# A change to a kernel

A Trainium2 kernel in raw Bass. Each change is traced through the code before it is run; then its result is given, and at the end why.

## The inputs

From the reference program:

~~~python
kernel_name = 'mk_perceiver_d1_seqx_r4_9c0083'
~~~

The reference program's inputs, by name, type and shape:

~~~text
x: float32 [2, 256, 256]
ctx_1024: float32 [2, 4096, 256]
L0_xattn_w_q: float32 [256, 1024]
L0_xattn_w_k: float32 [256, 1024]
L0_xattn_w_v: float32 [256, 1024]
L0_xattn_w_o: float32 [1024, 256]
L0_attn_Wq: float32 [256, 1024]
L0_attn_Wkv: float32 [256, 2048]
L0_attn_Wo: float32 [1024, 256]
L0_attn_pre_proj: float32 [16, 16]
L0_attn_post_proj: float32 [16, 16]
L0_attn_mem_k: float32 [16, 16, 64]
L0_attn_mem_v: float32 [16, 16, 64]
L0_ffn_w_gate: float32 [768, 256]
L0_ffn_w_up: float32 [768, 256]
L0_ffn_w_down: float32 [256, 768]
~~~

## The kernel

This version passes the check below. Parts that the changes do not touch are left out, as marked.

~~~python
from contextlib import ExitStack
import concourse.bass as bass
from concourse import mybir
F32 = mybir.dt.float32
F32R = mybir.dt.float32r
ALU = mybir.AluOpType
ACT = mybir.ActivationFunctionType
X = mybir.AxisListType.X
P = 128
BATCH, SEQ, D = 2, 256, 256
CTX = 4096
HEADS, DH = 16, 64
INNER = HEADS * DH
TOK_TILES = BATCH * SEQ // P
QT = SEQ // P
DC = D // P
PAIRS = HEADS // 2
SCALE = DH ** -0.5
# ... lines 19 to 28 left out
def wait_past(eng, sem, value):
    if not isinstance(value, int) or value > 0:
        eng.wait_ge(sem, value)
# ... lines 32 to 52 left out
def cross_attention(nc, x, ctx_in, w_q, w_k, w_v, w_o, x_res, ident):
    CHUNK = 512
    STEPS = CTX // CHUNK
    KT = CHUNK // P
    LOAD = 4
    LOADS = CTX // P // LOAD
    HALF = CTX // P // 2
    PAIR = 2 * DH
    V_TILES = HALF // STEPS
    A, B = 0, 1
    with ExitStack() as stack:
# ... lines 64 to 67 left out
        k_split = r.sbuf("k_split", [P, 2, CTX], F32R)
# ... lines 69 to 77 left out
        xnT = r.sbuf("xnT", [P, DC, BATCH * SEQ])
# ... lines 79 to 84 left out
        wq_pair = r.sbuf("wq_pair", [P, DC, 2 * DH])
# ... lines 86 to 89 left out
        k_staged_b = [prob_sum[DH:P, B, n * CHUNK:(n + 1) * CHUNK] for n in range(2)]
        recip = prob_sum[:, A, 2 * SEQ:3 * SEQ]
        outT = r.sbuf("outT", [P, SEQ])
        ones = r.sbuf("ones", [P, DH])
        scores = [r.psum("scores_a", [P, 2, CHUNK]), r.psum("scores_b", [P, 2, CHUNK])]
        k_ps = [r.psum("k_ps0", [P, CHUNK]), r.psum("k_ps1", [P, CHUNK])]
        v_ps = r.psum("v_ps", [P, CHUNK])
        out_ps = r.psum("out_ps", [P, CHUNK])
        flat_scores = [s[:, :, :].rearrange("p a b -> p (a b)") for s in scores]
        x_loaded = r.sem("x_loaded")
        SLOTS = 1 + len(more_rows)
        ctx_loaded = [r.sem(f"ctx_loaded{slot}") for slot in range(SLOTS)]
        w_loaded = r.sem("w_loaded")
        wo_loaded = r.sem("wo_loaded")
        ones_a = r.sem("ones_a")
        ident_made = r.sem("ident_made")
        consts_ready = r.sem("consts_ready")
        norm_chain = r.sem("norm_chain")
        inverse_std = r.sem("inverse_std")
        xT_made = r.sem("xT_made")
        xT_copied = r.sem("xT_copied")
        ctxT_made = r.sem("ctxT_made")
        ctx_high = r.sem("ctx_high")
        ctx_low = r.sem("ctx_low")
        w_high = r.sem("w_high")
        w_low = r.sem("w_low")
        wq_copied = r.sem("wq_copied")
        q_made = r.sem("q_made")
        q_high = r.sem("q_high")
        q_low = r.sem("q_low")
        k_made = r.sem("k_made")
        k_high = r.sem("k_high")
        k_staged = r.sem("k_staged")
        k_low = [r.sem("k_low_a"), r.sem("k_low_b")]
        k_copied = r.sem("k_copied")
        v_made = r.sem("v_made")
        v_copied = r.sem("v_copied")
        pre_made = r.sem("pre_made")
        max_done = r.sem("max_done")
        max_chain = r.sem("max_chain")
        maxT_made = r.sem("maxT_made")
        max_ready = r.sem("max_ready")
        scores_made = r.sem("scores_made")
        exp_done = r.sem("exp_done")
        sum_done = r.sem("sum_done")
        fold_done = r.sem("fold_done")
        pv_done = r.sem("pv_done")
        den_made = r.sem("den_made")
        recip_done = r.sem("recip_done")
        outT_ready = r.sem("outT_ready")
        y_made = r.sem("y_made")
        y_added = r.sem("y_added")
        def v_before(b, i):
            return b * (PAIRS + 1) * STEPS + (0 if is_first(i) else (i + 1) * STEPS)
        def v_pieces(b, i, parity, j):
            for_next = not (isinstance(i, int) and i == PAIRS - 1)
            if is_first(i):
                return [(2 * j, parity, for_next), (2 * j + 1, 1 - parity, False)]
            return [(j, parity, for_next)]
        def v_bank(m):
            return (out_ps, v_ps)[m % 2]
        def slot_of(n):
            slots = [m % SLOTS if m < LOADS else 0 for m in range(n + 1)]
            return slots[n], slots[:n].count(slots[n])
        def rows_of(n):
            slot = slot_of(n)[0]
            return ctx_rows[:, :, :] if slot == 0 else more_rows[slot - 1]
        def load_before(n):
# ... lines 158 to 168 stand in the diff
            act.wait_ge(ctxT_made, n + 1)
            for c, bank in enumerate(context_banks(n)):
                act.activation(ctxT_hi[:, c, n % LOADS * CHUNK:(n % LOADS + 1) * CHUNK], bank, ACT.Copy
                               ).then_inc(ctx_high, 1)
        def context_low(dve, n):
            keys = slice(n % LOADS * CHUNK, (n % LOADS + 1) * CHUNK)
            for c, bank in enumerate(context_banks(n)):
                dve.wait_ge(ctx_high, DC * n + c + 1)
                dve.tensor_tensor(ctxT_lo[:, c, keys], bank, ctxT_hi[:, c, keys].bitcast(F32), ALU.subtract
                                  ).then_inc(ctx_low, 1)
        def next_group(b, i, j):
            last_pair = isinstance(i, int) and i == PAIRS - 1 and b < BATCH - 1
# ... lines 181 to 186 stand in the diff
        ctx_tiles = ctx_in.rearrange("b (p t) d -> b p t d", p=P)
        block = stack.enter_context(nc.Block())
        @block.sync
        def _(sp):
            def load_weights(i):
                widths = (PAIR, PAIR, PAIR if isinstance(i, int) and i == PAIRS - 1 else 2 * PAIR)
                for n, (w, width) in enumerate(zip((w_q, w_k, w_v), widths)):
                    sp.dma_start(w_raw[:, :, n * PAIR:n * PAIR + width],
                                 w[:, bass.ds(i * PAIR, width)].rearrange("(c p) n -> p c n", p=P)
                                 ).then_inc(w_loaded, 16)
            sp.dma_start(x_res[:, :, :], x_tiles).then_inc(x_loaded, 16)
            for b in range(BATCH):
                for n in range(b * LOADS, (b + 1) * LOADS):
                    slot, before = slot_of(n)
                    if before > 0:
                        sp.wait_ge(ctxT_made, load_before(n) + 1)
                    tiles = slice(n % LOADS * LOAD, (n % LOADS + 1) * LOAD)
                    sp.dma_start(rows_of(n), ctx_tiles[b, :, tiles, :]).then_inc(ctx_loaded[slot], 16)
                    if n == SLOTS - 1:
                        load_weights(0)
                def body(it, b, i, parity):
                    wait_past(sp, w_low, it)
                    wait_past(sp, wq_copied, it)
                    if not is_first(it):
                        load_weights(i)
                    wait_past(sp, y_made, it)
                    sp.dma_start(wo_pair[:, :], w_o[bass.ds(i * P, P), :]).then_inc(wo_loaded, 16)
                pairs_of_batch(sp, b, body)
        @block.gpsimd
        def _(pool):
            pool.memset(ident[:, :], 0.0).then_inc(ident_made, 1)
            pool.wait_ge(ident_made, 1)
            pool.affine_select(out=ident[:, :], in_=ident[:, :], compare_op=ALU.not_equal, fill=1.0, base=0,
                               pattern=[[-1, P]], channel_multiplier=1).then_inc(ident_made, 1)
            pool.memset(ones[:, :], 1.0).then_inc(consts_ready, 1)
            pool.memset(neg_max[:, :, :], 0.0).then_inc(consts_ready, 1)
            invert_std(pool, moments, power, norm_chain, inverse_std)
            pool.wait_ge(norm_chain, NORMALISED)
            pool.memset(k_ones[DH:P, A, :].bitcast(F32), 0.0).then_inc(consts_ready, 1)
            pool.wait_ge(consts_ready, 3)
            pool.memset(k_ones[0:DH, B, :].bitcast(F32), 0.0).then_inc(consts_ready, 1)
            pool.wait_ge(consts_ready, 4)
            pool.memset(k_ones[0:1, B, :].bitcast(F32), 1.0).then_inc(consts_ready, 1)
            def body(it, b, i, parity):
                pool.wait_ge(w_high, it + 1)
                pool.tensor_tensor(w_lo[:, :, :], w_raw[:, :, PAIR:], w_hi[:, :, :].bitcast(F32),
                                   ALU.subtract).then_inc(w_low, 1)
                pool.wait_ge(w_low, it + 1)
                for j in range(STEPS):
                    keys = slice(j * CHUNK, (j + 1) * CHUNK)
                    pool.wait_ge(k_staged, STEPS * it + j + 1)
                    pool.wait_ge(k_high, 2 * (STEPS * it + j) + 2)
                    pool.tensor_tensor(k_split[0:DH, B, keys], k_staged_b[j % 2], k_split[DH:P, B, keys].bitcast(F32),
                                       ALU.subtract).then_inc(k_low[B], 1)
                pool.wait_ge(k_low[B], STEPS * (it + 1))
            pool.wait_ge(consts_ready, 5)
            for b in range(BATCH):
                pairs_of_batch(pool, b, body)
        @block.scalar
        def _(act):
            def split_weights(it, b, i):
                act.wait_ge(w_loaded, 48 * it + 48)
                wait_past(act, v_made, v_before(b, i))
                act.activation(w_hi[:, :, :], w_raw[:, :, PAIR:], ACT.Copy).then_inc(w_high, 1)
                act.activation(wq_pair[:, :, :], w_raw[:, :, 0:PAIR], ACT.Copy).then_inc(wq_copied, 1)
            def copy_v(b, i, parity, j):
                for m, half, for_next in v_pieces(b, i, parity, j):
                    act.wait_ge(v_made, v_before(b, i) + m + 1)
                    src = v_bank(m)[:, :].rearrange("p (t d) -> p t d", t=V_TILES)
                    tiles = slice(j * V_TILES, (j + 1) * V_TILES)
                    if for_next:
# ... lines 258 to 281 stand in the diff
                        act.activation(k_ones[0:DH, A, keys], k_split[0:DH, A, keys].bitcast(F32), ACT.Copy
                                       ).then_inc(k_copied, 1)
                        act.activation(k_ones[DH:P, B, keys], k_split[DH:P, B, keys].bitcast(F32), ACT.Copy
                                       ).then_inc(k_copied, 1)
                    if j > 3:
                        copy_v(b, i, parity, j - 4)
                copy_v(b, i, parity, STEPS - 3)
                copy_v(b, i, parity, STEPS - 2)
                act.wait_ge(maxT_made, it + 1)
                act.activation(q_low_max[DH:P, A, :], k_ps[0][DH:P, 0:SEQ], ACT.Copy).then_inc(max_ready, 1)
                for j in range(STEPS):
                    for h in (A, B):
                        n = 2 * (STEPS * it + j) + h
                        act.wait_ge(scores_made, n + 1)
                        if j >= 2 or not is_first(it):
                            act.wait_ge(sum_done, n - 3)
                            act.wait_ge(pv_done, STEPS * it + j - 1)
                        act.activation(probs[:, j % 2, h, :], flat_scores[h], ACT.Exp, scale=SCALE
# ... lines 300 to 307 stand in the diff
                if b == 0:
                    for n in range(LOADS):
                        context_high(act, n)
                        if n == LOADS - 3:
                            split_weights(0, 0, 0)
                    act.wait_ge(consts_ready, 5)
                    act.activation(k_ones[DH:DH + 1, A, :], ones[DH:DH + 1, 0:1].to_broadcast([1, CTX]), ACT.Copy
                                   ).then_inc(ones_a, 1)
                pairs_of_batch(act, b, body)
        @block.vector
        def _(dve):
            dve.wait_ge(x_loaded, 16)
            normalise_rows(dve, x_res, xn, stats, moments, norm_chain, inverse_std)
            def divide(before):
                dve.wait_ge(den_made, before + 1)
                dve.reciprocal(recip, out_ps[:, 0:SEQ]).then_inc(recip_done, 1)
                dve.wait_ge(recip_done, before + 1)
                wait_past(dve, y_made, before)
                dve.tensor_tensor(outT[:, :], out_ps[:, SEQ:2 * SEQ], recip, ALU.mult).then_inc(outT_ready, 1)
            def add_output(before, b):
                dve.wait_ge(y_made, before + 1)
                dst = x_res[:, b * QT:(b + 1) * QT, :]
                dve.tensor_tensor(dst, dst, out_ps[:, :].rearrange("p (t d) -> p t d", t=QT), ALU.add
                                  ).then_inc(y_added, 1)
            def body(it, b, i, parity):
                def low_queries():
                    dve.wait_ge(q_high, 4 * it + 4)
                    dve.tensor_tensor(q_low_max[0:DH, A, :], v_ps[0:DH, 0:SEQ], q_twice[0:DH, A, :].bitcast(F32),
# ... lines 336 to 343 stand in the diff
                        n = STEPS * it + j
                        ps = k_ps[j % 2]
                        dve.wait_ge(k_high, 2 * n + 1)
# ... lines 347 to 353 stand in the diff
                            dve.tensor_reduce(step_max[:, :, 1 - h, j - 1], scores[h][:, :, :], X, ALU.max
# ... lines 355 to 360 stand in the diff
                if is_first(it):
                    dve.wait_ge(consts_ready, 2)
                dve.tensor_scalar(neg_max[:, :, 0:P:DH], row_max[:, :, :], -1.0, None, ALU.mult
                                  ).then_inc(max_chain, 1)
                dve.wait_ge(maxT_made, it + 1)
                dve.tensor_copy(q_low_max[0:DH, B, :], k_ps[0][0:DH, 0:SEQ]).then_inc(max_ready, 1)
                for j in range(STEPS):
                    for h in (A, B):
                        n = 2 * (STEPS * it + j) + h
                        dve.wait_ge(exp_done, n + 1)
                        if j == 0:
                            dve.tensor_copy(prob_sum[:, h, :], probs[:, 0, h, :]).then_inc(sum_done, 1)
                        else:
                            dve.wait_ge(sum_done, n - 1)
                            dve.tensor_tensor(prob_sum[:, h, :], prob_sum[:, h, :], probs[:, j % 2, h, :], ALU.add
                                              ).then_inc(sum_done, 1)
                    if next_group(b, i, j) is not None:
                        context_low(dve, next_group(b, i, j))
                dve.wait_ge(sum_done, 2 * STEPS * (it + 1))
                half = KT * SEQ // 2
                dve.tensor_tensor(prob_sum[:, :, 0:half], prob_sum[:, :, 0:half], prob_sum[:, :, half:2 * half],
                                  ALU.add).then_inc(fold_done, 1)
                dve.wait_ge(fold_done, 2 * it + 1)
                dve.tensor_tensor(prob_sum[:, :, 0:SEQ], prob_sum[:, :, 0:SEQ], prob_sum[:, :, SEQ:2 * SEQ],
                                  ALU.add).then_inc(fold_done, 1)
                if next_group(b, i, STEPS) is not None:
                    context_low(dve, next_group(b, i, STEPS))
            for b in range(BATCH):
                for n in range(LOADS if b == 0 else 0):
                    context_low(dve, n)
                    if n == 3:
                        for c in range(DC):
                            dve.wait_ge(xT_made, c + 1)
                            dve.tensor_copy(xnT[:, c, :], k_ps[c][:, :]).then_inc(xT_copied, 1)
                pairs_of_batch(dve, b, body)
            divide(BATCH * PAIRS - 1)
            add_output(BATCH * PAIRS - 1, BATCH - 1)
        @block.tensor
        def _(pe):
            mm = pe.matmul
            pe.wait_ge(ident_made, 2)
            def transpose_context(n):
                slot, before = slot_of(n)
                pe.wait_ge(ctx_loaded[slot], 16 * (before + 1))
                if n >= LOADS:
                    pe.wait_ge(ctx_low, DC * n)
                elif n >= 2:
                    pe.wait_ge(ctx_low, DC * (n - 1))
                for t in range(LOAD):
                    for c in range(DC):
                        last = pe.transpose(context_banks(n)[c][:, t * P:(t + 1) * P],
                                            rows_of(n)[:, t, c * P:(c + 1) * P], ident[:, :])
                last.then_inc(ctxT_made, 1)
            def transpose_x():
                pe.wait_ge(norm_chain, NORMALISED)
                for c in range(DC):
                    for t in range(TOK_TILES):
                        last = pe.transpose(k_ps[c][:, t * P:(t + 1) * P], xn[:, t, c * P:(c + 1) * P], ident[:, :])
                    last.then_inc(xT_made, 1)
            def project_q(it, b):
                pe.wait_ge(wq_copied, it + 1)
                for c in range(DC):
                    last = mm(v_ps[:, 0:SEQ], wq_pair[:, c, :], xnT[:, c, b * SEQ:(b + 1) * SEQ],
                              start=(c == 0), stop=(c == DC - 1))
                last.then_inc(q_made, 1)
            def passes_of():
                return [(w, s, c) for w, s in ((w_hi, ctxT_lo), (w_lo, ctxT_hi), (w_hi, ctxT_hi)) for c in range(DC)]
            def project_k(it, j):
                passes = passes_of()
                for n, (w, s, c) in enumerate(passes):
                    last = mm(k_ps[j % 2][:, :], w[:, c, 0:PAIR], s[:, c, j * CHUNK:(j + 1) * CHUNK],
                              start=(n == 0), stop=(n == len(passes) - 1))
                last.then_inc(k_made, 1)
            def project_v(it, b, i, parity, j, tiles=None):
                passes = passes_of()
                pieces = v_pieces(b, i, parity, j)
                todo = [(piece, t) for piece in pieces for t in range(V_TILES)]
                if tiles is not None:
                    todo = todo[len(todo) // 2:] if tiles else todo[:len(todo) // 2]
                for (m, half, for_next), t in todo:
                    if t == 0 and m == 0:
                        wait_past(pe, y_added, it)
                    elif t == 0 and m == 1:
                        pe.wait_ge(q_low, 2 * it + 2)
                    elif t == 0:
                        pe.wait_ge(v_copied, v_before(b, i) + m - 1)
                    width = 2 * PAIR if for_next else PAIR
                    tile = half * HALF + j * V_TILES + t
                    for n, (w, s, c) in enumerate(passes):
                        last = mm(v_bank(m)[:, t * 2 * PAIR:t * 2 * PAIR + width], s[:, c, tile * P:(tile + 1) * P],
                                  w[:, c, PAIR:PAIR + width], start=(n == 0), stop=(n == len(passes) - 1))
                    if t == V_TILES - 1:
                        last.then_inc(v_made, 1)
            def scores_for_max(it, j):
                keys = slice(j * CHUNK, (j + 1) * CHUNK)
                for h in (A, B):
                    pe.wait_ge(k_low[h], STEPS * it + j + 1)
                    if j > 0:
                        pe.wait_ge(max_done, 2 * (STEPS * it + j - 1) + h + 1)
                    else:
                        wait_past(pe, exp_done, 2 * STEPS * it)
                    for qt in range(QT):
                        last = mm(scores[h][:, qt, :], q_twice[:, h, qt * P:(qt + 1) * P], k_split[:, h, keys],
                                  start=True, stop=True)
                    last.then_inc(pre_made, 1)
            def scores_by_keys(it, j, h):
                if j > 0:
                    pe.wait_ge(exp_done, 2 * (STEPS * it + j - 1) + h + 1)
                for t in range(KT):
                    keys = slice((j * KT + t) * P, (j * KT + t + 1) * P)
                    out = flat_scores[h][:, t * SEQ:(t + 1) * SEQ]
                    mm(out, k_split[:, h, keys], q_twice[:, h, :], start=True, stop=False)
                    last = mm(out, k_ones[:, h, keys], q_low_max[:, h, :], start=False, stop=True)
                last.then_inc(scores_made, 1)
            def product_with_v(it, b, i, parity, j):
                if j == 0:
                    pe.wait_ge(v_copied, v_before(b, i) + len(v_pieces(b, i, parity, 0)) * STEPS)
                pe.wait_ge(exp_done, 2 * (STEPS * it + j) + 2)
                for t in range(KT):
                    half, tile = (j * KT + t) // HALF, (j * KT + t) % HALF
                    v = v_near[:, tile, :] if half == parity else v_far[:, 1 - parity, tile, :]
                    for h in (A, B):
                        last = mm(out_ps[h * DH:(h + 1) * DH, SEQ:2 * SEQ], v[:, h * DH:(h + 1) * DH],
                                  probs[:, j % 2, h, t * SEQ:(t + 1) * SEQ],
                                  start=(j == 0 and t == 0), stop=(j == STEPS - 1 and t == KT - 1))
                last.then_inc(pv_done, 1)
            def sum_over_keys(it):
                pe.wait_ge(fold_done, 2 * it + 2)
                for h in (A, B):
                    last = mm(out_ps[h * DH:(h + 1) * DH, 0:SEQ], ones[:, :], prob_sum[:, h, 0:SEQ],
                              start=True, stop=True)
                last.then_inc(den_made, 1)
            def project_output(it):
                pe.wait_ge(outT_ready, it + 1)
                pe.wait_ge(wo_loaded, 16 * (it + 1))
                for qt in range(QT):
                    last = mm(out_ps[:, qt * D:(qt + 1) * D], outT[:, qt * P:(qt + 1) * P], wo_pair[:, :],
# ... lines 498 to 520 stand in the diff
                project_v(it, b, i, parity, STEPS - 4)
                scores_for_max(it, STEPS - 1)
                project_v(it, b, i, parity, STEPS - 3)
                project_v(it, b, i, parity, STEPS - 2)
                if is_first(it):
                    pe.wait_ge(consts_ready, 5)
                    pe.wait_ge(ones_a, 1)
                pe.wait_ge(max_chain, 2 * it + 2)
                for qt in range(QT):
                    last = pe.transpose(k_ps[0][:, qt * P:(qt + 1) * P], neg_max[:, qt, :], ident[:, :])
                last.then_inc(maxT_made, 1)
                project_v(it, b, i, parity, STEPS - 1, tiles=0)
                pe.wait_ge(q_low, 2 * it + 2)
                pe.wait_ge(max_ready, 2 * it + 2)
                pe.wait_ge(k_copied, 2 * STEPS * (it + 1))
                for j in range(STEPS):
                    for h in (A, B):
                        scores_by_keys(it, j, h)
                    if j == 0:
                        project_v(it, b, i, parity, STEPS - 1, tiles=1)
                    if j > 0:
# ... lines 542 to 547 stand in the diff
            for b in range(BATCH):
                for n in range(LOADS if b == 0 else 0):
                    transpose_context(n)
                    if n == 2:
                        transpose_x()
                if b == 0:
                    pe.wait_ge(xT_copied, DC)
                pairs_of_batch(pe, b, body)
            sum_over_keys(BATCH * PAIRS - 1)
            project_output(BATCH * PAIRS - 1)
MEM = 16
KEYS = MEM + SEQ
ROWS = P // HEADS
GPS = 2
STEP_ROWS = GPS * ROWS
SA_STEPS = SEQ // STEP_ROWS
RING = 3
LOW = -3.0e38
PADDED = MEM + SEQ
SECOND = P // STEP_ROWS - 1
TAIL = KEYS - 2 * P
TAIL_ROWS = 32
FF = 768
FC = FF // P
BLOCK = 32
NB = FF * D // P // BLOCK
W_MAX = 2.0 ** 3 - 1.0
ROUND = 1.5 * 2.0 ** 23
TINY = 1e-12
WT_BANKS = FF * D // P // 512
GATE, UP, DOWN = range(3)
W_OPS = 9
W_PARTS = 6
def load_ffn_weight(sp, dst, w, loaded):
    sp.dma_start(dst.rearrange("p (t i) -> p t i", t=w.shape[0] // P),
                 w.rearrange("(t p) i -> p t i", p=P)).then_inc(loaded, 16)
def quantise_weight(dve, part, w, scales, chain, done):
    blocks = [P, NB, BLOCK]
    w = w.rearrange("p (b k) -> p b k", k=BLOCK)
    top, bottom, scale, inverse = (scales[:, n, :] for n in range(4))
    if part == 0:
        dve.tensor_reduce(top, w, X, ALU.max).then_inc(chain, 1)
    elif part == 1:
        dve.tensor_reduce(bottom, w, X, ALU.min).then_inc(chain, 1)
    elif part == 2:
        dve.wait_ge(chain, done + 2)
        dve.scalar_tensor_tensor(top, bottom, -1.0, top, ALU.mult, ALU.max).then_inc(chain, 1)
        dve.wait_ge(chain, done + 3)
        dve.tensor_scalar(scale, top, 1.0 / W_MAX, TINY, ALU.mult, ALU.max).then_inc(chain, 1)
        dve.wait_ge(chain, done + 4)
        dve.reciprocal(inverse, scale).then_inc(chain, 1)
    elif part == 3:
        dve.wait_ge(chain, done + 5)
        dve.tensor_tensor(w, w, inverse.unsqueeze(2).to_broadcast(blocks), ALU.mult).then_inc(chain, 1)
    elif part == 4:
        dve.wait_ge(chain, done + 6)
        dve.tensor_scalar(w, w, ROUND, ROUND, ALU.add, ALU.subtract).then_inc(chain, 1)
        dve.wait_ge(chain, done + 7)
        dve.tensor_scalar(w, w, W_MAX, -W_MAX - 1.0, ALU.min, ALU.max).then_inc(chain, 1)
    else:
        dve.wait_ge(chain, done + 8)
        dve.tensor_tensor(w, w, scale.unsqueeze(2).to_broadcast(blocks), ALU.mult).then_inc(chain, 1)
def transpose_weight(pe, w, row_tiles, k, out, ident):
    width = FF * D // P // row_tiles
    c, t = k // row_tiles, k % row_tiles
    return pe.transpose(out, w[:, t * width + c * P:t * width + (c + 1) * P], ident[:, :])
def self_attention(nc, w_q, w_kv, w_o, pre_proj, post_proj, mem_k, mem_v, w_gate, w_up, hidden_wT,
                   x_res, ident):
    with ExitStack() as stack:
# ... lines 617 to 625 left out
        mixed_tail = r.sbuf("mixed_tail", [BATCH * TAIL_ROWS, HEADS, STEP_ROWS])
# ... lines 627 to 630 left out
        xnT = r.sbuf("xnT2", [P, DC, BATCH * PADDED + TAIL_ROWS - TAIL])
        xnT_tokens = xnT[:, :, 0:BATCH * PADDED].rearrange("p c (b n) -> p c b n", b=BATCH)[:, :, :, MEM:PADDED]
# ... lines 633 to 636 left out
        q_sb = r.sbuf("q_sb", [P, PAIRS, BATCH * SEQ])
        kT = r.sbuf("kT", [P, PAIRS, BATCH, KEYS])
        v_sb = r.sbuf("v_sb", [P, TOK_TILES, INNER])
        v_tail = r.sbuf("v_tail", [BATCH * TAIL_ROWS, INNER])
        memk_sb = r.sbuf("memk_sb", [P, 2, DH])
# ... lines 642 to 682 left out
        regrouped = [[r.sem(f"regrouped_{eng}{pair}") for pair in range(PAIRS)] for eng in ("sp", "pool")]
# ... lines 684 to 707 left out
        def mix_group(n, g, keys):
            places = mix_places(n, 0, keys)
# ... lines 710 to 720 left out
        def regroup(eng, b, t, half):
            if b > 0:
                eng.wait_ge(mix_made, (b - 1) * SA_STEPS + (t + 1) * SA_STEPS // QT)
            for h in range(half, HEADS, 2):
                n = (b * QT + t) * PAIRS + h // 2
                eng.wait_ge(dots_copied[n % 2], n // 2 + 1)
                keys = dot_keys(t)
                eng.dma_start(grouped[h * ROWS:(h + 1) * ROWS, t, :, 0:keys], dots_sb[:, h, 0:keys]
# ... lines 729 to 731 left out
        def _(sp):
# ... lines 733 to 742 left out
            for b in range(BATCH):
                for t in range(QT):
                    regroup(sp, b, t, 0)
                if b == 0:
                    for eng in range(2):
                        sp.wait_ge(proj_copied[eng], NPROJ // 2)
                    for m in range(BATCH):
# ... lines 750 to 752 left out
        def _(pool):
# ... lines 754 to 765 left out
            for b in range(BATCH):
# ... lines 767 to 777 left out
        def copy_projection(copy, n):
# ... lines 779 to 783 left out
            elif kind == K:
                ins = copy(kT[:, m, :, MEM:KEYS], src.rearrange("p (b n) -> p b n", b=BATCH))
            elif m >= 2 * TOK_TILES:
                ins = copy(v_tail[:, (m % 2) * 512:(m % 2 + 1) * 512], src[0:BATCH * TAIL_ROWS])
# ... lines 788 to 790 left out
        def copy_dots(eng, scaled_copy, n):
            t = n // PAIRS % QT
            pair = n % PAIRS
            keys = dot_keys(t)
            eng.wait_ge(dots_made, n + 1)
            if n >= PAIRS:
                for half in range(2):
                    eng.wait_ge(regrouped[half][pair], 16 * (n // PAIRS))
            scaled_copy(dots_sb[:, 2 * pair:2 * pair + 2, 0:keys], bank[n % 2][:, :, 0:keys]
# ... lines 800 to 808 left out
        def _(act):
            def copy(out, src):
                return act.activation(out, src, ACT.Copy)
            def scaled_copy(out, src):
                return act.activation(out, src, ACT.Copy, scale=SCALE)
# ... lines 814 to 817 left out
            def exponentials(n):
                keys = step_keys(n % SA_STEPS)
# ... lines 820 to 823 left out
                for g in range(GPS):
                    act.activation(expd[:, n % RING, g, 0:keys], mix_group(n, g, keys), ACT.Exp,
# ... lines 826 to 848 left out
            for b in range(BATCH):
# ... lines 850 to 856 left out
                if b < BATCH - 1:
# ... lines 858 to 861 left out
                if b < BATCH - 1:
                    copy_scores(b + 1, 1)
        @block.vector
        def _(dve):
            normalise_rows(dve, x_res, xn, stats, moments, norm_chain, inverse_std)
            dve.wait_ge(padded, 1)
            for c in range(DC):
                dve.wait_ge(xT_made, c + 1)
                dve.tensor_copy(xnT_tokens[:, c], bank[0][:, c, :].rearrange("p (b n) -> p b n", b=BATCH)
# ... lines 871 to 877 left out
            for b in range(BATCH):
# ... lines 879 to 906 left out
            def maximum(n):
                keys = step_keys(n % SA_STEPS)
                dve.wait_ge(mix_made, n + 1)
                lasts, places = mix_places(n, keys - STEP_ROWS, keys), mix_places(n, 0, keys)
# ... lines 911 to 929 left out
            def copy_mixed(n):
# ... lines 931 to 933 left out
                if n % SA_STEPS == SA_STEPS - 1:
                    rows = slice(n // SA_STEPS * TAIL_ROWS, n // SA_STEPS * TAIL_ROWS + TAIL)
# ... lines 936 to 953 left out
            for b in range(BATCH):
# ... lines 955 to 964 left out
                if b < BATCH - 1:
# ... lines 966 to 972 left out
        def _(pe):
# ... lines 974 to 988 left out
            def project(n):
# ... lines 990 to 992 left out
                if n == 3:
                    small_constants()
                    pe.wait_ge(memk_copied, BATCH)
                if n >= 4:
                    pe.wait_ge(proj_copied[n % 2], (n - 4) // 2 + 1)
                for c in range(DC):
# ... lines 999 to 1002 left out
                    else:
# ... lines 1004 to 1008 left out
                        else:
                            w = [xnT[:, c, b * PADDED + QT * P:b * PADDED + QT * P + TAIL_ROWS] for b in range(BATCH)]
                    if kind == V and m >= 2 * TOK_TILES:
                        for b in range(BATCH):
# ... lines 1013 to 1017 left out
            def dots(n):
                t, b, pair = n // PAIRS % QT, n // PAIRS // QT, n % PAIRS
                keys = dot_keys(t)
                if n >= 2:
                    pe.wait_ge(dots_copied[n % 2], (n - 2) // 2 + 1)
                for half in range(2):
                    tokens = (b * QT + t) * P
                    rows = slice(half * DH, (half + 1) * DH)
                    last = mm(bank[n % 2][:, half, 0:keys], q_sb[rows, pair, tokens:tokens + P],
                              kT[rows, pair, b, 0:keys], start=True, stop=True)
                last.then_inc(dots_made, 1)
            def mix(n):
                b, s = n // SA_STEPS, n % SA_STEPS
                keys = step_keys(s)
# ... lines 1032 to 1037 left out
                for g in range(GPS):
                    group = s * GPS + g
                    last = mm(mix_group(n, g, keys), kron[:, 0, :, :].rearrange("p k r -> p (k r)"),
                              grouped[:, group // (P // ROWS), group % (P // ROWS), 0:keys], start=True, stop=True)
# ... lines 1042 to 1058 left out
            def product_with_v(n):
# ... lines 1060 to 1062 left out
                tail = slice(b * TAIL_ROWS, b * TAIL_ROWS + TAIL)
                heads = [(2 * pair + half, bank[2 + n % 2][half * DH:(half + 1) * DH, 0, :]) for half in range(2)]
                for k, out in heads:
                    mm(out[:, 0:SEQ], v_sb[:, b * QT, k * DH:(k + 1) * DH], mixed[0][:, k, :], start=True, stop=False)
                for k, out in heads:
                    mm(out[:, SECOND * STEP_ROWS:SEQ], v_sb[:, b * QT + 1, k * DH:(k + 1) * DH], mixed[1][:, k, :],
                       start=False, stop=False)
                for k, out in heads:
                    last = mm(out[:, SEQ - STEP_ROWS:SEQ], v_tail[tail, k * DH:(k + 1) * DH], mixed_tail[tail, k, :],
# ... lines 1072 to 1081 left out
            def dots_of_pair(m):
                for eng in range(2):
                    pe.wait_ge(proj_copied[eng], m + 1)
# ... lines 1085 to 1096 left out
            for eng in range(2):
                pe.wait_ge(proj_copied[eng], NPROJ // 2)
# ... lines 1099 to 1109 left out
            for b in range(BATCH):
                first = b * SA_STEPS
                for eng in range(2):
                    pe.wait_ge(dots_copied[eng], (b + 1) * QT * PAIRS // 2)
# ... lines 1114 to 1122 left out
                pe.wait_ge(memv_in, 16 * BATCH)
                if b < BATCH - 1:
# ... lines 1125 to 1127 left out
                if b < BATCH - 1:
# ... lines 1129 to 1132 left out
def gated_ffn(nc, w_down, hidden_wT, x_res, out, ident):
    A_MAX = 2.0 ** 15 - 1.0
    U_STEPS = 65536.0
    N = BATCH * SEQ
    TOP, BOTH, SCL, INV = FC, FC + 1, FC + 2, FC + 3
    with ExitStack() as stack:
# ... lines 1139 to 1194 left out
        thirds = [slice(k * FC // 3, (k + 1) * FC // 3) for k in range(3)]
        def round_pass(eng, which, m, t):
# ... lines 1197 to 1200 left out
            return eng.tensor_scalar(t, t, one, two, op_one, op_two)
# ... lines 1202 to 1232 left out
        def _(act):
# ... lines 1234 to 1242 left out
            for which, place in ((GATES, gate), (UPS, up)):
                for c in range(FC):
                    n = (which - GATES) * FC + c
                    act.wait_ge(hidden_made, n + 1)
                    act.activation(place[:, c, :], hidden_bank(n)[:, :], ACT.Copy).then_inc(hidden_copied, 1)
# ... lines 1248 to 1252 left out
                    if which == UPS and c % 2 == 1:
                        n = c // 2
                        act.wait_ge(wT_made, n + 1)
                        act.activation(downT[:, 2 * n:2 * n + 2, :].rearrange("p c d -> p (c d)"),
                                       bank[6 + n % 2][:, :], ACT.Copy).then_inc(wT_copied, 1)
# ... lines 1258 to 1422 left out
~~~

## The check

Each version is built for the chip and then run in the instruction-level simulator with its race detector on. The run must end, and the outputs must be finite and agree with the reference within bounds. A version can fail by a data race, a semaphore race, a deadlock, NaN or inf, wrong values, a read of memory that it has not written, or a refusal by the build. The simulator fills memory that was never written with NaN and refuses most reads of bytes that still belong to an earlier tile.

## Change 1, to the kernel above

~~~diff
--- before.py
+++ after.py
@@ -158,11 +158,12 @@
             return max(m for m in range(n) if slot_of(m)[0] == slot_of(n)[0])
         def pairs_of_batch(eng, b, body):
             body(b * PAIRS, b, 0, 0)
-            with eng.Fori(0, PAIRS // 2 - 1) as k:
+            with eng.Fori(0, PAIRS // 2 - 2) as k:
                 for parity in (1, 0):
                     i = k * 2 + (2 - parity)
                     body(b * PAIRS + i, b, i, parity)
-            body((b + 1) * PAIRS - 1, b, PAIRS - 1, 1)
+            for i in range(PAIRS - 3, PAIRS):
+                body(b * PAIRS + i, b, i, i % 2)
         def context_banks(n):
             return [k_ps[c][:, :] if n >= LOADS else scores[n % 2][:, c, :] for c in range(DC)]
         def context_high(act, n):
@@ -181,6 +182,8 @@
             return (b + 1) * LOADS + j - 1 if last_pair and j > 0 else None
         def is_first(it):
             return isinstance(it, int) and it == 0
+        def stays_in_batch(i):
+            return not (isinstance(i, int) and i == PAIRS - 1)
         def last_batch(b, i):
             return b - 1 if is_first(i) else b
         x_tiles = x.rearrange("b (t p) d -> p (b t) d", p=P)
@@ -258,24 +261,35 @@
                         act.activation(v_far[:, parity, tiles, :], src[:, :, PAIR:2 * PAIR], ACT.Copy)
                     own = v_near[:, tiles, :] if half == parity else v_far[:, half, tiles, :]
                     act.activation(own, src[:, :, 0:PAIR], ACT.Copy).then_inc(v_copied, 1)
-            def body(it, b, i, parity):
-                if not is_first(it):
-                    split_weights(it, b, i)
+            def high_queries(it):
                 act.wait_ge(q_made, it + 1)
                 for h in (A, B):
                     for half in (0, DH):
                         act.activation(q_twice[half:half + DH, h, :], v_ps[h * DH:(h + 1) * DH, 0:SEQ],
                                        ACT.Copy).then_inc(q_high, 1)
+            def high_keys(it, j):
+                keys = slice(j * CHUNK, (j + 1) * CHUNK)
+                act.wait_ge(k_made, STEPS * it + j + 1)
+                ps = k_ps[j % 2]
+                act.activation(k_split[0:DH, A, keys], ps[0:DH, :], ACT.Copy).then_inc(k_high, 1)
+                act.activation(k_split[DH:P, B, keys], ps[DH:P, :], ACT.Copy).then_inc(k_high, 1)
+            def stage_keys(it, j):
+                if j >= 2:
+                    act.wait_ge(k_low[B], STEPS * it + j - 1)
+                else:
+                    wait_past(act, den_made, it)
+                act.activation(k_staged_b[j % 2], k_ps[j % 2][DH:P, :], ACT.Copy).then_inc(k_staged, 1)
+            def body(it, b, i, parity):
+                if is_first(i):
+                    if b > 0:
+                        split_weights(it, b, i)
+                    high_queries(it)
                 for j in range(STEPS + 1):
                     if j < STEPS:
                         keys = slice(j * CHUNK, (j + 1) * CHUNK)
-                        act.wait_ge(k_made, STEPS * it + j + 1)
-                        ps = k_ps[j % 2]
-                        act.activation(k_split[0:DH, A, keys], ps[0:DH, :], ACT.Copy).then_inc(k_high, 1)
-                        act.activation(k_split[DH:P, B, keys], ps[DH:P, :], ACT.Copy).then_inc(k_high, 1)
-                        if j >= 2:
-                            act.wait_ge(k_low[B], STEPS * it + j - 1)
-                        act.activation(k_staged_b[j % 2], ps[DH:P, :], ACT.Copy).then_inc(k_staged, 1)
+                        if j > 0 or is_first(i):
+                            high_keys(it, j)
+                        stage_keys(it, j)
                     if j > 0:
                         keys = slice((j - 1) * CHUNK, j * CHUNK)
                         act.wait_ge(k_high, 2 * (STEPS * it + j))
@@ -300,8 +314,13 @@
                                        ).then_inc(exp_done, 1)
                     if j == 0:
                         copy_v(b, i, parity, STEPS - 1)
+                    if j == 3 and stays_in_batch(i):
+                        split_weights(it + 1, b, i + 1)
                     if next_group(b, i, j) is not None:
                         context_high(act, next_group(b, i, j))
+                if stays_in_batch(i):
+                    high_queries(it + 1)
+                    high_keys(it + 1, 0)
                 if next_group(b, i, STEPS) is not None:
                     context_high(act, next_group(b, i, STEPS))
             for b in range(BATCH):
@@ -336,8 +355,6 @@
                                       ALU.subtract).then_inc(q_low, 1)
                     dve.tensor_tensor(q_low_max[DH:P, B, :], v_ps[DH:P, 0:SEQ], q_twice[DH:P, B, :].bitcast(F32),
                                       ALU.subtract).then_inc(q_low, 1)
-                if not is_first(it):
-                    divide(it - 1)
                 for j in range(STEPS + 1):
                     if j < STEPS:
                         keys = slice(j * CHUNK, (j + 1) * CHUNK)
@@ -347,7 +364,7 @@
                         dve.tensor_tensor(k_split[DH:P, A, keys], ps[0:DH, :], k_split[0:DH, A, keys].bitcast(F32),
                                           ALU.subtract).then_inc(k_low[A], 1)
                     if j == 1 and not is_first(it):
-                        add_output(it - 1, last_batch(b, i))
+                        divide(it - 1)
                     if j > 0:
                         for h in (A, B):
                             dve.wait_ge(pre_made, 2 * (STEPS * it + j - 1) + h + 1)
@@ -355,6 +372,8 @@
                                               ).then_inc(max_done, 1)
                     if j == 2:
                         low_queries()
+                        if not is_first(it):
+                            add_output(it - 1, last_batch(b, i))
                 dve.wait_ge(max_done, 2 * STEPS * (it + 1))
                 dve.tensor_reduce(row_max[:, :, :], step_max[:, :, :, :], X, ALU.max).then_inc(max_chain, 1)
                 dve.wait_ge(max_chain, 2 * it + 1)
@@ -498,23 +517,27 @@
                               start=True, stop=True)
                 last.then_inc(y_made, 1)
             def body(it, b, i, parity):
-                project_q(it, b)
-                if not is_first(it):
-                    sum_over_keys(it - 1)
-                pe.wait_ge(w_low, it + 1)
+                if is_first(i):
+                    project_q(it, b)
                 for j in range(STEPS):
                     if j >= 2:
                         pe.wait_ge(k_low[A], STEPS * it + j - 1)
                         pe.wait_ge(k_staged, STEPS * it + j - 1)
                     if is_first(i):
+                        pe.wait_ge(w_low, it + 1)
                         pe.wait_ge(ctx_low, DC * (j + 1 if b == 0 else (b + 1) * LOADS))
-                    project_k(it, j)
-                    if j == 1 and not is_first(it):
-                        project_output(it - 1)
+                    if j > 0 or is_first(i):
+                        project_k(it, j)
+                    if j == (0 if is_first(i) else 1) and not is_first(it):
+                        sum_over_keys(it - 1)
                     if j == 2 and is_first(i):
                         pe.wait_ge(ctx_low, DC * (b + 1) * LOADS)
                     if j > 1:
+                        if j == 2:
+                            pe.wait_ge(q_high, 4 * it + 4)
                         scores_for_max(it, j - 2)
+                    if j == 2 and not is_first(it):
+                        project_output(it - 1)
                     if j > 3:
                         project_v(it, b, i, parity, j - 4)
                 scores_for_max(it, STEPS - 2)
@@ -542,6 +565,10 @@
                         product_with_v(it, b, i, parity, j - 1)
                     if next_group(b, i, j) is not None:
                         transpose_context(next_group(b, i, j))
+                if stays_in_batch(i):
+                    project_q(it + 1, b)
+                    pe.wait_ge(w_low, it + 2)
+                    project_k(it + 1, 0)
                 product_with_v(it, b, i, parity, STEPS - 1)
                 if next_group(b, i, STEPS) is not None:
                     transpose_context(next_group(b, i, STEPS))
~~~

### Trace

1. Hunks in order.
- `pairs_of_batch`: `Fori` runs `PAIRS // 2 - 2` = 2 trips, then Python bodies for i = 5, 6, 7.
- `stays_in_batch`: new helper.
- Scalar: body split into `high_queries`, `high_keys` and `stage_keys`. `stage_keys` gains a `den_made` wait. `split_weights(it + 1)` moves to exp step j=3, and queries plus keys 0 of the next pair to the end of the body. Touches w_hi, wq_pair, q_twice, k_split, k_staged_b.
- Vector: `divide(it - 1)` moves to j=1, `add_output` to j=2.
- Tensor: `project_q` and `project_k(.,0)` of the next pair move to the end of the body; `sum_over_keys` to j=1 (0 for a first pair), `project_output` to j=2; the `w_low` wait moves and a `q_high` wait is added. Touches v_ps, k_ps[0], out_ps.

2. Indices. k=0,1 gives `i = k * 2 + (2 - parity)` = 1,2,3,4 with parities 1,0,1,0. Then 5,6,7 take `i % 2` = 1,0,1. Every pair appears once, with its old parity. `stays_in_batch` is false only for int 7; loop expressions reach 4, so True is right. Pair 6 loads columns 768 to 1023, in bounds.

3. Weights of the next pair: can w_hi be overwritten while still read? At it=0, `split_weights(1, 0, 1)` waits `w_loaded` 96 and `v_made` 16 (`v_before(0,1)` = 2*8). Pair 0 makes 16 pieces, so every `project_v` has ended, and `project_k` precedes them on the in-order TensorE. At it=3, v_before(0,4)=40 = 16+8*3: complete. At it=14, v_before(1,7)=72+64=136, and batch 1 through i=6 makes 16+48=64 above 72: 136. GpSimd's earlier read of w_hi ended before `w_low` it+1, which SP awaited before the load now being waited on. wq_pair's reader `project_q(it)` ended before `q_made` it+1, which ScalarE has awaited. Pool overwrites w_lo only after `w_high` it+2.

4. Does the DMA for it+1 arrive, or does SP sit behind something later? SP's body(it) waits `y_made` it, produced by TensorE at j=2 of body(it), before the exp loop. Body(it+1) on SP then needs `w_low` it+1 and `wq_copied` it+1, both old. So `w_loaded` 48*(it+1)+48 is reachable by exp step 3. Loads of successive pairs cannot mix their counts, since `w_low` it+1 implies the previous 48 arrived.

5. `project_q(it + 1)` writes v_ps. Former contents: the query product, read by `low_queries`, and V piece m=7 (15 for a first pair), copied by `copy_v(..., STEPS - 1)`. TensorE waited `q_low` 2*it+2 before the scores, and `product_with_v` at j=0 waits all `v_copied` of the pair. Both happen before the loop ends. Its `start` clears only v_ps; the open accumulation group is in out_ps, another bank, so its has_written bits survive, as the Trainium skill's PSUM page scopes a clear to one bank and the written quadrants.

6. `project_k(it + 1, 0)` writes k_ps[0], which held transposed maxima. Both readers increment `max_ready`, and TensorE waited 2*it+2. `w_low` it+2 orders w_lo and, through Pool's own wait, w_hi. Context transposes into k_ps occur only for pair 7, where this block is skipped. In batch 1, body(8) waits `ctx_low` 2*16=32 before writing k_ps[0], which covers group 15.

7. ScalarE at the end of the body: `high_queries(it + 1)` overwrites q_twice. Score readers are closed by the last exp's `scores_made` 16*(it+1); VectorE's `low_queries` reads are closed transitively through `q_low`. `high_keys(it + 1, 0)` overwrites k_split columns 0 to 511: scores are finished by the same wait, k_ones copies by `k_copied`, and Pool and VectorE reads by `k_low` under the scores. k_high then stands at 16*(it+1)+2, which suits VectorE's 2n+1 and Pool's 2n+2.

8. Staging: k_staged_b lies in prob_sum[64:128, B, 0:1024], whose columns 0 to 255 are read by `sum_over_keys(it-1)`. That sum is now later than `k_made`, so an old implicit order is gone. `wait_past(act, den_made, it)` stands before both j=0 and j=1, and den_made = it is exactly the sum for it-1. The folds precede it via `fold_done` 2*it. Later j follows in ScalarE order. recip sits in the A half, disjoint.

9. Deadlock walk for it=1. ScalarE stage 0 awaits den_made 1. TensorE j=0 does nothing; j=1 has no k_low or k_staged wait, performs `project_k(1,1)`, then the sum, needing `fold_done` 2 from VectorE's previous body. den_made arrives. VectorE j=1: k_low[A] for step 1 needs ScalarE high_keys 1, which comes after stage 0, now free; then divide produces outT_ready 1. TensorE j=2: k_low[A] 9, k_staged 9, project_k, `q_high` 8, scores step 0, then project_output awaiting outT_ready 1 and wo_loaded 32. wo(1) is loaded after y_made 1, but project_output(0) waits 16*(0+1)=16, not 32; this corrects the previous sentence. wo(0) is loaded behind no wait but those of batch 0's context loads on `ctxT_made`, whose transposes come before pair 0, so no cycle.

10. Continuing: VectorE j=2 reduces step 1, whose scores TensorE issues at j=3 with no need of y_added. Then `low_queries`, `add_output`. TensorE j=4 `scores_for_max(2)` needs max_done of step 1, then `project_v` m=0 needs y_added 1; add_output precedes nothing it needs. m=1 needs q_low, already issued. For b=1 first, j=0 sum supplies den_made 8 after ctx_low 32 and w_low 9; the last context_low closes VectorE's body(7), whose inputs are not behind the sum. SP's weights for it=8 need old counts only.

11. out_ps uses: sum(it-1) clears the bank's bits after pv's last matmul stopped; data in columns 256 to 511 stays. divide reads both halves before outT_ready; project_output writes only afterwards; add_output reads before y_added; project_v m=0 waits it. outT is rewritten only after `y_made` for the earlier pair. No engine pair overlaps in that bank.

12. Other banks: in k_ps[0], VectorE reads partitions 0 to 63 while ScalarE may read 64 to 127. The skill's PSUM page allows different quadrants of one bank together. low_queries waits q_high 4it+4, so v_ps has one reader at a time. k_ps[0]'s next write, step 2, waits k_low[A] and k_staged 8it+1; the k_split B copy is earlier in ScalarE's FIFO.

13. Cross-pair tails: the first copy into prob_sum of pair it follows divide on VectorE and den_made, so the sum's reads ended; Pool's staged reads ended through k_low[B] under the scores. After the batches, sum 15, divide 15, output 15 and add 15 keep their order. In pair 8, `last_batch(1, 0)` = 0 sends add_output(7) to batch 0's rows.

14. Weighing: no fault found. Riskiest is the staging write over prob_sum, closed by `wait_past(act, den_made, it)`; next, the early v_ps write, closed by `q_low` and `v_copied` waits. Lines left out in the kernel could hide a bound on register expressions, but nothing printed points there. The forecast is that this version should pass.

Verdict before the run: it passes the check (chance of passing: 89 in 100).

### Result

The version passed the check. It also gave the right result on a Trainium2 chip.

## Why change 1 passed

A near version deadlocked:

~~~text
DeadlockException: Deadlock detected!
simulate(): machine quiescent with 43 timeline(s) still parked — deadlock:
  core 0 I-141: parked on SemWait { wait: SyncWait { sync_type: semaphore, id: 115, ant_name: Some("ctxT_made"), wait_mode: sem_ge_imm, wait_value: Some(12), wait_reg: None }, receive_overhead_ns: 0 }
  core 0 I-2041: parked on SemWait { wait: SyncWait { sync_type: semaphore, id: 106, ant_name: Some("w_loaded"), wait_mode: sem_ge_imm, wait_value: Some(432), wait_reg: None }, receive_overhead_ns: 4 }
[cut]
~~~

From that version to this one (the hunks that bear on the fault; 4 others are left out):

~~~diff
--- before.py
+++ after.py
@@ -183,8 +183,4 @@
         def is_first(it):
             return isinstance(it, int) and it == 0
-        def next_pair(b, i):
-            if not (isinstance(i, int) and i == PAIRS - 1):
-                return b, i + 1
-            return (b + 1, 0) if b < BATCH - 1 else None
         def stays_in_batch(i):
             return not (isinstance(i, int) and i == PAIRS - 1)
@@ -285,4 +281,8 @@
                 act.activation(k_staged_b[j % 2], k_ps[j % 2][DH:P, :], ACT.Copy).then_inc(k_staged, 1)
             def body(it, b, i, parity):
+                if is_first(i):
+                    if b > 0:
+                        split_weights(it, b, i)
+                    high_queries(it)
                 for j in range(STEPS + 1):
                     if j < STEPS:
@@ -315,14 +315,13 @@
                     if j == 0:
                         copy_v(b, i, parity, STEPS - 1)
-                    if j == 3 and next_pair(b, i) is not None:
-                        split_weights(it + 1, *next_pair(b, i))
+                    if j == 3 and stays_in_batch(i):
+                        split_weights(it + 1, b, i + 1)
                     if next_group(b, i, j) is not None:
                         context_high(act, next_group(b, i, j))
-                if next_pair(b, i) is not None:
+                if stays_in_batch(i):
                     high_queries(it + 1)
+                    high_keys(it + 1, 0)
                 if next_group(b, i, STEPS) is not None:
                     context_high(act, next_group(b, i, STEPS))
-                if stays_in_batch(i):
-                    high_keys(it + 1, 0)
             for b in range(BATCH):
                 if b == 0:
~~~

The easiest place to break is the batch border. SP runs one program in order, and before pair 8's weights it issues batch 1's context loads behind `sp.wait_ge(ctxT_made, load_before(n) + 1)`.

The near version called `split_weights(it + 1, *next_pair(b, i))` at exp step 3 of pair 7 as well. That asks for `w_loaded` 48 * 8 + 48 = 432, the value in the message. ScalarE stops there, before `context_high` of group 10 in the same step. `transpose_context(11)` needs `ctx_low` 2 * 11 = 22, which includes group 10, so `ctxT_made` stays at 11. SP is parked on 12, ahead of the load that would give 432. The printed pair fits this cycle; that I-141 is SP's and I-2041 ScalarE's is likely, since the message names no engines.

Here `if j == 3 and stays_in_batch(i)` skips pair 7, and `if b > 0: split_weights(it, b, i)` runs at the start of body(8). By then ScalarE has issued every `context_high` of groups 8 to 15, so SP can pass. Inside a batch, the only context loads that can stand between two weight loads are those of batch 0 after `load_weights(0)`, and the transposes they wait for come before pair 0.

The deciding rule comes from the code: waits in one engine's program block all that follows them. The message shows two waits of the cycle.

The other risk, staging over `prob_sum`, is closed by `wait_past(act, den_made, it)`.

The trace in hindsight. The forecast was right, but the trace passed the batch border in a few words. Step 4 asked whether SP sits behind something later, and looked only at the waits in SP's `body`. Step 10 said that SP's weights for it=8 "need old counts only" without naming the context loads ahead of them, which wait on `ctxT_made`, 12 included, raised during pair 7. The conclusion holds only because the split for pair 8 stays at the start of body(8).

Step 9 is false in "project_output awaiting outT_ready 1 and wo_loaded 32": `project_output(0)` waits 16, as the step itself then corrects. Steps 5 to 8 and 11 to 13 recount correctly. The pass settles the doubt about left-out lines for these inputs, and the separate chip run gave the right result.

To carry over. When a wait for a later iteration's load is moved earlier, list everything the issuing queue must pass before that load, and check at the batch border that none of it needs work the waiting engine does only afterwards.
